# A change to a kernel

A Trainium2 kernel in raw Bass. Each change is traced through the code before it is run; then its result is given, and at the end why.

## The inputs

From the reference program:

~~~python
kernel_name = 'mk_adaln_ffn_d1_seqx_r4_3c47a5'
_drawn_inputs = setup_inputs
def setup_inputs(seed: int=0):
    np.random.seed(seed)
    _w = jnp.asarray
    def _rec_inputs():
        import jax
        import jax.numpy as jnp
        _rk = jax.random.key(seed)
        x = -7.109e-05 + 0.9999 * jax.random.normal(jax.random.fold_in(_rk, 1), (64, 64, 1024), jnp.float32)
        _lenS = 64 - jax.random.randint(jax.random.fold_in(_rk, 7), (64,), 0, max(1, 64 // 4) + 1, jnp.int32)
        _lenS2 = 64 - jax.random.randint(jax.random.fold_in(_rk, 8), (64,), 0, max(1, 64 // 4) + 1, jnp.int32)
        itok_B_0_15 = jax.random.randint(jax.random.fold_in(_rk, 11), (64,), 0, 16, jnp.int32)
        return (x, itok_B_0_15)
    x, itok_B_0_15 = _rec_inputs()
    def _L0_cond_setup():
        import jax, jax.numpy as jnp
        import numpy as np
        NUM_CONDITIONS = 16
        IN_CH = 64
        OUT_CH = 64
        B = 64
        T = 1024
        key = jax.random.key(seed)
        k_x, k_w, k_c = jax.random.split(key, 3)
        x = jax.random.normal(k_x, (B, IN_CH, T), dtype=jnp.float32)
        bound = float(np.sqrt(6.0 / IN_CH))
        weights = jax.random.uniform(k_w, (NUM_CONDITIONS, IN_CH, OUT_CH), dtype=jnp.float32, minval=-bound, maxval=bound)
        condition = jax.random.randint(k_c, (B,), 0, NUM_CONDITIONS, dtype=jnp.int64)
        return {'x': x, 'weights': weights, 'condition': condition}
    _L0_cond_all = _L0_cond_setup()
    _L0_cond_in = {k: v for k, v in _L0_cond_all.items() if k in ('weights',)}
    del _L0_cond_all
    def _L0_ffn_setup():
        import jax, jax.numpy as jnp
        import numpy as np
        import math
        B, S, IN, OUT = (4, 512, 1024, 1024)
        E, R, K = (8, 64, 128)
        SCALE = 64.0 / 64.0
        MULTIPLIER = 1.0
        key = jax.random.key(seed)
        ks = jax.random.split(key, 6)
        return {'x': jax.random.normal(ks[0], (B, S, IN), jnp.float32), 'W_org': jax.random.normal(ks[1], (OUT, IN), jnp.float32) * 0.02, 'lora_down': jax.random.normal(ks[2], (E, IN, R), jnp.float32) * 0.02, 'lora_up': jax.random.normal(ks[3], (E, R, OUT), jnp.float32) * 0.02, 'lora_keys': jax.random.normal(ks[4], (E, K), jnp.float32), 'Wq': jax.random.normal(ks[5], (K, IN), jnp.float32) * 0.02}
    _L0_ffn_all = _L0_ffn_setup()
    _L0_ffn_in = {k: v for k, v in _L0_ffn_all.items() if k in ('W_org', 'lora_down', 'lora_up', 'lora_keys', 'Wq')}
    del _L0_ffn_all
    return {'x': x, 'itok_B_0_15': itok_B_0_15, 'L0_cond_weights': _L0_cond_in['weights'], 'L0_ffn_W_org': _L0_ffn_in['W_org'], 'L0_ffn_lora_down': _L0_ffn_in['lora_down'], 'L0_ffn_lora_up': _L0_ffn_in['lora_up'], 'L0_ffn_lora_keys': _L0_ffn_in['lora_keys'], 'L0_ffn_Wq': _L0_ffn_in['Wq']}
def setup_inputs(seed=0):
    import zlib
    import numpy as np
    out = dict(_drawn_inputs(seed))
    spreads = {}
    factors = {'L0_ffn_lora_keys': 8.0, 'L0_ffn_Wq': 8.0}
    for name, (base, spread) in spreads.items():
        noise = np.random.default_rng([zlib.crc32(name.encode()), seed]).standard_normal(out[name].shape)
        drawn = base * np.exp(spread * noise) if base else spread * noise
        out[name] = jnp.asarray(drawn.astype(out[name].dtype))
    for name, factor in factors.items():
        out[name] = (out[name] * factor).astype(out[name].dtype)
    return out
~~~

## The kernel

This version passes the check below. Parts that the changes do not touch are left out, as marked.

~~~python
from contextlib import ExitStack
import concourse.bass as bass
from concourse import mybir
P = 128
F32 = mybir.dt.float32
F32R = mybir.dt.float32r
I32 = mybir.dt.int32
ALU = mybir.AluOpType
ACT = mybir.ActivationFunctionType
AX = mybir.AxisListType
PASSES = ((0, 0), (1, 0), (0, 1))
P1, P2, P6, P7, P5, P3, P4 = range(7)
NS = 7
SLOT = {P1: 0, P2: 1, P7: 2, P3: 3, P5: 4, P6: 5, P4: 6}
QB = 32
def adaln_ffn(
    nc: bass.Bass,
    x: bass.AP,
    cond: bass.AP,
    cond_w: bass.AP,
    w_org: bass.AP,
    lora_down: bass.AP,
# ... lines 23 to 26 left out
):
    B, C, IN = x.shape
    NCOND = cond_w.shape[0]
    OUT = w_org.shape[0]
    E, _, R = lora_down.shape
    K = wq.shape[0]
    ER = E * R
    BT = P // C
    T = B // BT
    NQ = T // 4
    NP = T // 2
    KC = IN // P
    EC = ER // P
    OC = OUT // P
    N = 512
    BQ = 4 * BT
    DP = 4
    EP = E // DP
# ... lines 45 to 47 left out
    out_rows = out.rearrange("(j a) (d h) s -> j h (a d) s", a=4, h=2)
# ... lines 49 to 53 left out
    y_dram = nc.dram_tensor("y_dram", [NP, P, KC, 2, P], F32, kind="Internal").ap()
    t_dram = nc.dram_tensor("t_dram", [NS, P, 4, N], F32, kind="Internal").ap()
    r_dram = nc.dram_tensor("r_dram", [NP, P, 4, N], F32, kind="Internal").ap()
    BASE = 16512
    with ExitStack() as ctx:
        def at(name, offset, shape, dt=F32):
            return nc.alloc_sbuf_tensor_at(name, shape, dt, offset=BASE + offset)
        def psum(name, shape):
            return ctx.enter_context(nc.psum_tensor(name, shape, F32))
        def sem(name):
            return ctx.enter_context(nc.semaphore(name))
# ... lines 65 to 79 left out
        tb = [[at(f"tb_{s}{n}", tb_at[n] + 8192 * m, [P, 4, N], F32R) for n in range(NS)] for m, s in enumerate("hl")]
# ... lines 81 to 83 left out
        ba = [[at(f"ba_{s}{n}", ba_at[n][m], [P, 4, P], F32R) for n in range(NS)] for m, s in enumerate("hl")]
# ... lines 85 to 90 left out
        blk = [at(f"blk_{n}", (182272, 190464, 16384)[n], [P, 4, N]) for n in range(3)]
        spot = [202752]
        def small(name, shape, dt=F32):
            size = 4
            for d in shape[1:]:
                size *= d
            offset = spot[0]
            spot[0] += -(-size // 32) * 32
            return at(name, offset, shape, dt)
# ... lines 100 to 120 left out
        h_ps = psum("h_ps", [P, 2, N])
        x_ps = psum("x_ps", [P, 2, N])
        w_ps = psum("w_ps", [P, 2, N])
# ... lines 124 to 145 left out
        out_stored = [sem(f"out_stored_{i}") for i in range(3)]
# ... lines 147 to 194 left out
        bs_ready = [sem(f"bs_ready_{n}") for n in range(4)]
        ba_hi = [sem(f"ba_hi_{n}") for n in range(NS)]
        ba_lo = [sem(f"ba_lo_{n}") for n in range(NS)]
        base_done = [sem(f"base_done_{n}") for n in range(NS)]
        b1_ready = sem("b1_ready")
        b2_ready = sem("b2_ready")
        b4_ready = sem("b4_ready")
        o11_ready = sem("o11_ready")
        o12_ready = sem("o12_ready")
        o21_ready = sem("o21_ready")
        o22_ready = sem("o22_ready")
        x_added = sem("x_added")
        def down_piece(s, n):
            return down[s][:, :, n * EP * R:(n + 1) * EP * R].rearrange("p k (a r) -> p a k r", a=EP)
        def raw_piece(n):
            return down_raw[n][:, :].rearrange("p (a k r) -> p a k r", a=EP, k=KC)
        def g_block(j, h, c):
            return g32[:, j % 2, 2 * c:2 * c + 2, :].rearrange(
                "p m (a h d) -> p m a h d", a=4, h=2)[:, :, :, h, :]
        def g_slot(s, n):
            return ga[s][:, n, :, :].rearrange("p m (a d) -> p m a d", a=4)
        def g_sum(n):
            return gs[:, n, :, :].rearrange("p m (a d) -> p m a d", a=4)
        def b_block(p, h, c):
            return yb[p % 2][c][:, :, :, :].rearrange(
                "p k i (b h d) -> p k (i b) h d", b=2, h=2)[:, :, :, h, :]
        def b_slot(s, n):
            return ba[s][n][:, :, :].rearrange("p k (a d) -> p k a d", a=4)
        def b_sum(n):
            return bs[n][:, :, :].rearrange("p k (a d) -> p k a d", a=4)
        FIRST = (0, 1, 2, 4, 6, 3, 5, 7)
        BY_DVE = (0, 2, 4, 6)
        BY_ACT = (1, 3, 5, 7)
        BEFORE = {6: 0, 3: 1, 5: 2, 7: 4, 8: 6, 9: 3}
        def made(n):
            return FIRST.index(n) + 1 if n < 8 else n + 1
        def tile_made(t):
            return max(made(2 * t), made(2 * t + 1))
        def cw_count(t):
            return BT * (t if t < 2 else t - 2)
        def table_of(which):
            return table[:, :, :].rearrange("c n (d h) -> c n h d", h=2)[:, bass.ds(which, 1), :, :]
        def copied(n):
            if n >= 8:
                return y_copied, n - 3
            if n in BY_DVE:
                return y_copied_dve, BY_DVE.index(n) + 1
            return y_copied, BY_ACT.index(n) + 1
        def y_bank(n):
            if n < 8:
                return (y_ps, w_ps)[n in (2, 4, 5, 7)][:, n not in (0, 6, 2, 5), :]
            return y_ps[:, n % 2, :]
        def down_half(s, n, r):
            return down_piece(s, n)[:, :, 4 * r:4 * r + 4, :]
        def raw_half(n, r):
            return raw_piece(n)[:, :, 4 * r:4 * r + 4, :]
        U11, U12 = up_raw[:, 0:2, 0, :], up_raw[:, 0:2, 1, :]
        U21, U22 = up_raw[:, 2:4, 0, :], up_raw[:, 2:4, 1, :]
        TU = {P1: U11, P2: U21, P3: U22, P6: U22, P7: U12, P5: U11, P4: U21}
        def pair(p):
            return (p + NP - 2) % NP
        block = ctx.enter_context(nc.Block())
        @block.sync
        def _(sp):
            def load_x(t):
                i = t % 4
                if t >= 4:
                    sp.wait_ge(y_done, tile_made(t - 4))
                sp.dma_start(x_sb[:, i, :], x_v[t, :, :]).then_inc(x_loaded[i], 16)
            def load_down(n):
                sp.dma_start(raw_piece(n).rearrange("p a k r -> p (a k) r"), down_v[n]).then_inc(down_loaded[n], 16)
            def load_up(n):
                sp.dma_start(up_raw[:, n, :, :].rearrange("p h s -> p (h s)"), up_v[n]).then_inc(up_loaded[n], 16)
            def store_y(n):
                t, r = n // 2, n % 2
                sp.wait_ge(*copied(n))
                sp.dma_start(y_dram[t // 2, :, 4 * r:4 * r + 4, t % 2, :],
                             y_full[:, n % 8, :, :]).then_inc(y_stored[n % 8], 16)
            def store_r(j, b, ready):
                sp.wait_ge(ready, j + 1)
                sp.dma_start(r_dram[j, :, b, :], blk[j % 2][:, b, :]).then_inc(blk_stored[j % 2], 16)
            def load_w(s):
                c, k = s // 2, s % 2
                if s >= 1:
                    sp.wait_ge(w_turned, s)
                for h in range(2):
                    sp.dma_start(w_raw[:, h, :, :],
                                 org_v[c + 4 * h].rearrange("p (a f) -> p a f", a=2)[:, :, 2 * P * k:2 * P * (k + 1)]
                                 ).then_inc(w_loaded, 16)
            def store_t(s):
                c, k = s // 2, s % 2
                sp.wait_ge(t_sum, 4 * (s + 1))
                for i in range(2):
                    sp.dma_start(t_dram[:, :, 2 * k + i, c * P:(c + 1) * P].rearrange("n p f -> p n f"),
                                 st[s % 2][:, :, i, :]).then_inc(blk_stored[s % 2], 16)
            def load_t(n):
                sp.dma_start(tb_f[n][:, :, :].rearrange("p k f -> p (k f)"),
                             t_dram[SLOT[n]].rearrange("p k f -> p (k f)")).then_inc(t_loaded[n], 16)
            def load_yb(p, c):
                for n in range(4 * pair(p), 4 * pair(p) + 4):
                    sp.wait_ge(y_stored[n % 8], 16 * (n // 8 + 1))
                sp.dma_start(yb[p % 2][c][:, :, :, :].rearrange("p k i n -> p (k i n)"),
                             y_dram[pair(p), :, 4 * c:4 * c + 4, :, :].rearrange("p k i n -> p (k i n)")
                             ).then_inc(yb_loaded[p % 2], 16)
            def load_r(p):
                sp.dma_start(blk[p % 3][:, :, :].rearrange("p b s -> p (b s)"),
                             r_dram[pair(p), :, :, :].rearrange("p b s -> p (b s)")).then_inc(r_loaded[p % 3], 16)
            def load_xb(p, h):
                sp.dma_start(blkx[:, h, :, :].rearrange("p n s -> p (n s)"), x_rows[pair(p), h]).then_inc(xb_loaded[h], 16)
            def load_xz():
                sp.wait_ge(g_ready, EC * NQ)
                sp.dma_start(blkz[:, :, :, :].rearrange("p h n s -> p h (n s)"),
                             x_rows[pair(NP - 1)].rearrange("h q s -> q h s")).then_inc(xz_loaded, 16)
            def store_out(p, b, added):
                if p + 1 < NP:
                    sp.wait_ge(x_added, 4 * p + added)
                else:
                    sp.wait_ge((o11_ready, o12_ready, o21_ready, o22_ready)[b], NP)
                h, n = b // 2, b % 2
                sp.dma_start(out_rows[pair(p), h][:, n * N:(n + 1) * N], blk[p % 3][:, b, :]).then_inc(out_stored[p % 3], 16)
            def load_down_half(n, r, done):
                for e in range(EP):
                    sp.dma_start(raw_half(n, r)[:, e, :, :],
                                 lora_down[EP * n + e].rearrange("(k p) r -> p k r", k=KC)[:, 4 * r:4 * r + 4, :]
                                 ).then_inc(done, 16)
            sp.dma_start(x_sb[:, 0, 0:4 * P], x_v[0, :, 0:4 * P]).then_inc(x_loaded[0], 16)
            sp.dma_start(table[:, :, :], table_v).then_inc(table_loaded, 16)
            sp.dma_start(x_sb[:, 0, 4 * P:8 * P], x_v[0, :, 4 * P:8 * P]).then_inc(x_rest_loaded, 16)
            for t in range(1, 4):
                load_x(t)
            load_down_half(0, 0, down_loaded[0])
            load_down_half(1, 0, down_loaded[1])
            load_down_half(0, 1, down_rest_loaded)
            load_down_half(1, 1, down_rest_loaded)
            sp.dma_start(wq_raw[:, :], wq).then_inc(wq_loaded, 16)
            load_x(4)
            store_y(0)
            store_y(1)
            load_down(2)
            load_down(3)
            load_x(5)
            store_y(2)
# ... lines 337 to 348 left out
            for q in range(NQ - 1):
# ... lines 350 to 353 left out
                for m in range(4):
                    store_y(n + 2 * m)
                    store_y(n + 2 * m + 1)
                    if q < NQ - 2:
                        load_x(t + 4 + m)
                    if 1 <= q <= 4 and m == 1:
                        if q < 4:
                            load_w(2 * q)
                        store_t(2 * q - 2)
                    if 1 <= q <= 4 and m == 2:
                        store_t(2 * q - 1)
                if q == NQ - 2:
                    sp.wait_ge(y_done, 2 * T)
                    for i in range(2):
                        sp.wait_ge(blk_stored[i], 64 * q + 128)
                    load_t(P2)
                for j in (j0, j1):
                    store_r(j, 0, c11_ready)
                    store_r(j, 3, c22_ready)
                    store_r(j, 1, c12_ready)
                    store_r(j, 2, c21_ready)
            load_yb(0, 0)
            for r in range(2):
                sp.wait_ge(y_lo[r], T)
# ... lines 378 to 382 left out
            load_t(P6)
            load_t(P7)
            for n in (P1, P2, P4):
                sp.wait_ge(ga_hi[n], NP - 1)
                sp.wait_ge(ga_lo[n], NP - 1)
            for n in range(4):
                sp.wait_ge(s_ready[n], NP - 1)
            load_yb(0, 1)
            load_t(P5)
            load_t(P3)
            sp.wait_ge(up_done[P6], NP)
            sp.wait_ge(up_done[P7], NP)
            load_t(P4)
            sp.wait_ge(up_done[P4], NP)
            load_yb(1, 0)
            load_yb(1, 1)
            load_xb(0, 0)
            load_xb(0, 1)
            for i in range(2):
                sp.wait_ge(blk_stored[i], 64 * (NQ - 1) + 128)
            load_r(2)
            for p in range(NP):
                store_out(p, 0, 1)
                store_out(p, 3, 2)
                if p + 2 < NP:
                    if p >= 1:
                        sp.wait_ge(out_stored[(p - 1) % 3], 64 * ((p - 1) // 3 + 1))
                        load_r(p + 2)
                    for n in (P1, P2, P4):
                        sp.wait_ge(ba_hi[n], p + 1)
                        sp.wait_ge(ba_lo[n], p + 1)
                    for n in range(4):
                        sp.wait_ge(bs_ready[n], p + 1)
                    load_yb(p + 2, 0)
                    load_yb(p + 2, 1)
                store_out(p, 1, 3)
                if p + 2 < NP:
                    load_xb(p + 1, 0)
                store_out(p, 2, 4)
                if p + 2 < NP:
                    load_xb(p + 1, 1)
                if p == NP - 4:
                    load_xz()
            for i in range(3):
                sp.wait_ge(out_stored[i], 64 * ((NP - 1 - i) // 3 + 1))
        @block.gpsimd
        def _(pool):
            def split_y(t):
                pool.wait_ge(y_hi[1], t + 1)
                pool.tensor_tensor(yq[1][:, 4:8, t * P:(t + 1) * P], y_full[:, 2 * t + 1, :, :],
                                   yq[0][:, 4:8, t * P:(t + 1) * P], ALU.subtract).then_inc(y_lo[1], 1)
            def rows_of(t):
                return [pool.value_load(cond_sb[0:1, BT * t + b:BT * t + b + 1], min_val=0, max_val=NCOND - 1)
                        for b in range(BT)]
            def turn_cw(t, rows):
                if t >= 3:
                    pool.wait_ge(y_done, tile_made(t - 3))
                for b in range(BT):
                    pool.wait_ge(cw_ready, cw_count(t) + b)
                    pool.tensor_copy(cws[b * C:(b + 1) * C, t % 3, b:b + 1, :, :], table_of(rows[b])).then_inc(cw_ready, 1)
            def add_xz(b):
                p = NP - 1
                pool.wait_ge(r_loaded[p % 3], 16 * ((p - 2) // 3 + 1))
                pool.wait_ge(xz_loaded, 16)
                pool.tensor_tensor(blk[p % 3][:, b, :], blk[p % 3][:, b, :], blkz[:, b // 2, b % 2, :],
                                   ALU.add).then_inc(xz_added, 1)
            def add_x(p, b, ready):
                h, n = b // 2, b % 2
                pool.wait_ge(ready, p + 1)
                pool.wait_ge(xb_loaded[h], 16 * (p + 1))
                pool.tensor_tensor(blk[p % 3][:, b, :], blk[p % 3][:, b, :], blkx[:, h, n, :],
                                   ALU.add).then_inc(x_added, 1)
            pool.memset(cws[:, :, :, :, :], 0.0).then_inc(first_steps, 1)
            pool.memset(ident[:, :], 0.0).then_inc(first_steps, 1)
            pool.memset(ones_r[:, :].bitcast(F32), 1.0).then_inc(first_steps, 1)
            pool.wait_ge(first_steps, 2)
            pool.affine_select(out=ident[:, :], in_=ident[:, :], compare_op=ALU.not_equal, fill=1.0,
                               base=0, pattern=[[-1, P]], channel_multiplier=1).then_inc(first_steps, 1)
            pool.wait_ge(cond_loaded, 16)
            rows_0 = rows_of(0)
            rows_1 = rows_of(1)
            pool.wait_ge(first_steps, 4)
            pool.wait_ge(table_loaded, 16)
            turn_cw(0, rows_0)
            turn_cw(1, rows_1)
            rows_4 = rows_of(4)
            rows_5 = rows_of(5)
            pool.wait_ge(cw_ready, cw_count(4))
            turn_cw(4, rows_4)
            pool.wait_ge(cw_ready, cw_count(5))
            for t in range(3):
                split_y(t)
            pool.wait_ge(y_lo[1], 3)
            turn_cw(5, rows_5)
            pool.wait_ge(cw_ready, cw_count(6))
            split_y(3)
            pool.wait_ge(y_lo[1], 4)
            for q in range(NQ - 1):
                for m in range(2 if q == 0 else 0, 4):
                    turn_cw(4 * (q + 1) + m, rows_of(4 * (q + 1) + m))
            for p in range(NP - 1):
                add_x(p, 0, o11_ready)
                if p == NP - 2:
                    add_xz(0)
                    add_xz(2)
                add_x(p, 3, o22_ready)
                if p == NP - 2:
                    add_xz(3)
                    add_xz(1)
                add_x(p, 1, o12_ready)
                add_x(p, 2, o21_ready)
        @block.scalar
        def _(act):
            def copy(dst, src, done):
                nc.scalar.activation(dst, src, ACT.Copy).then_inc(done, 1)
            def rows_of(t):
                return [act.value_load(cond_sb[0:1, BT * t + b:BT * t + b + 1], min_val=0, max_val=NCOND - 1)
                        for b in range(BT)]
            def turn_cw(t, rows):
                for b in range(BT):
                    copy(cws[b * C:(b + 1) * C, t % 3, b:b + 1, :, :], table_of(rows[b]), cw_by_act)
            def copy_y(n):
                t, r = n // 2, n % 2
                act.wait_ge(y_done, made(n))
                if n >= 8:
                    act.wait_ge(y_summed, max(n - 7, 8))
                    act.wait_ge(y_lo[r], t - 3)
                    act.wait_ge(y_stored[n % 8], 16 * (n // 8))
                copy(y_full[:, n % 8, :, :], y_bank(n).rearrange("p (k n) -> p k n", k=4), y_copied)
            def split_y(n):
                t, r = n // 2, n % 2
                i = t % 4
                if n in BY_DVE:
                    act.wait_ge(y_done, made(n))
                    copy(yq[0][:, 0:4, i * P:(i + 1) * P], y_bank(n).rearrange("p (k n) -> p k n", k=4), y_hi[0])
                    return
                act.wait_ge(*copied(n))
                if n >= 8:
                    act.wait_ge(*((h_part, n // 8) if r == 0 else (h_done, EC * (n // 8))))
                copy(yq[0][:, 4 * r:4 * r + 4, i * P:(i + 1) * P], y_full[:, n % 8, :, :], y_hi[r])
            def split_down(n):
                act.wait_ge(down_loaded[n], 16)
                copy(down_piece(0, n), raw_piece(n), down_hi)
            def split_down_half(n, r):
                if r == 0:
                    act.wait_ge(down_loaded[n], 16 * EP)
                else:
                    act.wait_ge(down_rest_loaded, 16 * 2 * EP)
                copy(down_half(0, n, r), raw_half(n, r), down_hi)
            def split_z(q):
                act.wait_ge(z_ready, q + 1)
                copy(zs[:, 0, :], z[:, :], z_hi)
            def exps(q):
                act.wait_ge(sdiff_ready, q + 1)
                nc.scalar.activation(sexp[:, :, :], sdiff[:, :, :], ACT.Exp,
                                     scale=1.0 / (C * float(K) ** 0.5)).then_inc(sexp_ready, 1)
            def hi_block(j, n, h, c):
                act.wait_ge(g_ready, EC * (j // 2) + 2 * c + 2)
                if j == 0 and n == P1:
                    act.wait_ge(down_lo[2], 1)
                    act.wait_ge(down_lo[3], 1)
                if j >= 1:
                    act.wait_ge(up_done[n], j)
                copy(g_slot(0, n), g_block(j, h, c), ga_hi[n])
            def hi_sum(j, n, s):
                act.wait_ge(s_ready[s], j + 1)
                if j >= 1:
                    act.wait_ge(up_done[n], j)
                copy(g_slot(0, n), g_sum(s), ga_hi[n])
            def take_r(j, b, after, ready):
                act.wait_ge(up_done[after], j + 1)
                if j < 2:
                    value = 6 + j
                    act.wait_ge(tu_hi, value)
                    act.wait_ge(tu_lo, value)
                else:
                    act.wait_ge(blk_stored[j % 2], 64 * (j // 2) + 32 * min(j // 2, 4))
                copy(blk[j % 2][:, b, :], x_ps[:, j % 2, :], ready)
            def split_up(n, value):
                act.wait_ge(tu_sum, value)
                copy(tu[0][:, n, :, :], TU[n], tu_hi)
            def split_t(n, part=slice(0, 4)):
                act.wait_ge(t_loaded[n], 16)
                copy(tb[0][n][:, part, :], tb_f[n][:, part, :], tb_hi)
            def spread_w(s, half):
                i = s % 2
                act.wait_ge(w_turned, s + 1)
                for b in (2 * half, 2 * half + 1):
                    for f in range(4):
                        copy(st[i][QB * f:QB * (f + 1), 0:4, :, QB * b:QB * (b + 1)].rearrange("p n k f -> p (n k) f"),
                             wt[i][QB * b:QB * (b + 1), :, QB * f:QB * (f + 1)], w_copied)
            def b_hi_block(p, n, h, c):
                act.wait_ge(yb_loaded[p % 2], 32 * (p // 2 + 1))
                if p >= 1:
                    act.wait_ge(base_done[n], p)
                copy(b_slot(0, n), b_block(p, h, c), ba_hi[n])
            def b_hi_sum(p, n, s):
                act.wait_ge(bs_ready[s], p + 1)
                if p >= 1:
                    act.wait_ge(base_done[n], p)
                copy(b_slot(0, n), b_sum(s), ba_hi[n])
            act.dma_start(cond_sb[:, :], cond_v).then_inc(cond_loaded, 16)
# ... lines 585 to 712 left out
            split_t(P7, slice(2, 4))
            act.wait_ge(up_done[P4], NP)
            b_hi_sum(0, P6, 1)
            split_t(P5)
# ... lines 717 to 733 left out
        def _(dve):
            def sub(dst, a, b, done):
                nc.vector.tensor_tensor(dst, a, b, ALU.subtract).then_inc(done, 1)
            def add(dst, a, b, done):
                nc.vector.tensor_tensor(dst, a, b, ALU.add).then_inc(done, 1)
            def copy_y(n):
                dve.wait_ge(y_hi[0], BY_DVE.index(n) + 1)
                nc.vector.tensor_copy(y_full[:, n % 8, :, :],
                                      y_bank(n).rearrange("p (k n) -> p k n", k=4)).then_inc(y_copied_dve, 1)
            def sum_y(n):
                t, r = n // 2, n % 2
                dve.wait_ge(*copied(n))
                if n >= 8:
                    dve.wait_ge(yg_ready, n // 8)
                nc.vector.tensor_reduce(ysum[:, 4 * r:4 * r + 4, BT * (t % 4):BT * (t % 4) + BT],
                                        y_full[:, n % 8, :, :].rearrange("p k (b d) -> p k b d", b=BT),
                                        AX.X, ALU.add).then_inc(y_summed, 1)
            def split_y(n):
                t, r = n // 2, n % 2
                i = t % 4
                dve.wait_ge(y_hi[r], t + 1)
                if n in BY_DVE:
                    sub(yq[1][:, 0:4, i * P:(i + 1) * P], y_bank(n).rearrange("p (k n) -> p k n", k=4),
                        yq[0][:, 0:4, i * P:(i + 1) * P], y_lo[0])
                    return
                sub(yq[1][:, 4 * r:4 * r + 4, i * P:(i + 1) * P], y_full[:, n % 8, :, :],
                    yq[0][:, 4 * r:4 * r + 4, i * P:(i + 1) * P], y_lo[r])
            def split_down(n):
                dve.wait_ge(down_loaded[n], 16)
                dve.wait_ge(down_hi, n + 3)
                sub(down_piece(1, n), raw_piece(n), down_piece(0, n), down_lo[n])
            def split_down_half(n, r):
                if r == 0:
                    dve.wait_ge(down_loaded[n], 16 * EP)
                else:
                    dve.wait_ge(down_rest_loaded, 16 * 2 * EP)
                dve.wait_ge(down_hi, 2 * r + n + 1)
                sub(down_half(1, n, r), raw_half(n, r), down_half(0, n, r), down_lo[n])
            def gate_sums(q):
# ... lines 773 to 785 left out
                nc.vector.tensor_reduce(z[:, :].rearrange("p (b e) -> p b e", b=BQ), yg[:, :, :, :], AX.X,
                                        ALU.add).then_inc(z_ready, 1)
            def split_z(q):
                dve.wait_ge(z_ready, q + 1)
                dve.wait_ge(z_hi, q + 1)
                sub(zs[:, 1, :], z[:, :], zs[:, 0, :], z_lo)
            def softmax_first(q):
                dve.wait_ge(scores_done, q + 1)
                nc.vector.tensor_reduce(ssb[:, :, :].rearrange("p b e -> p (b e)"),
                                        scores.rearrange("p (h n) -> p n h", h=2), AX.X,
                                        ALU.add).then_inc(scores_ready, 1)
                dve.wait_ge(scores_ready, q + 1)
                nc.vector.tensor_reduce(smax[:, :], ssb[:, :, :], AX.X, ALU.max).then_inc(soft_steps, 1)
                dve.wait_ge(soft_steps, 3 * q + 1)
                nc.vector.tensor_tensor(sdiff[:, :, :], ssb[:, :, :],
                                        smax[:, :].unsqueeze(2).to_broadcast([P, BQ, E]),
                                        ALU.subtract).then_inc(sdiff_ready, 1)
            def softmax_last(q):
                dve.wait_ge(sexp_ready, q + 1)
                nc.vector.tensor_reduce(ssum[:, :], sexp[:, :, :], AX.X, ALU.add).then_inc(soft_steps, 1)
                dve.wait_ge(soft_steps, 3 * q + 2)
                nc.vector.reciprocal(srec[:, :], ssum[:, :]).then_inc(soft_steps, 1)
                dve.wait_ge(soft_steps, 3 * q + 3)
                for e in range(2):
                    rows64 = slice(e * R, (e + 1) * R)
                    nc.vector.tensor_tensor(coef[rows64, :, :],
                                            sexp[rows64, :, :].rearrange("p b (m e) -> p m b e", e=2)[:, :, :, e],
                                            srec[rows64, :].unsqueeze(1).to_broadcast([R, EC, BQ]),
                                            ALU.mult).then_inc(coef_ready, 1)
# ... lines 815 to 828 left out
            def sum_1(j):
                dve.wait_ge(g_ready, EC * (j // 2) + 4)
                if j >= 1:
                    dve.wait_ge(ga_hi[P5], j)
                    dve.wait_ge(ga_lo[P5], j)
                add(g_sum(0), g_block(j, 1, 0), g_block(j, 1, 1), s_ready[0])
            def sum_2(j):
                dve.wait_ge(s_ready[0], j + 1)
                if j >= 1:
                    dve.wait_ge(ga_hi[P6], j)
                    dve.wait_ge(ga_lo[P6], j)
                    dve.wait_ge(s_ready[3], j)
                sub(g_sum(1), g_sum(0), g_block(j, 0, 0), s_ready[1])
            def sum_3(j):
                dve.wait_ge(g_ready, EC * (j // 2) + 2)
                if j >= 1:
                    dve.wait_ge(ga_hi[P7], j)
                    dve.wait_ge(ga_lo[P7], j)
                sub(g_sum(2), g_block(j, 0, 0), g_block(j, 1, 0), s_ready[2])
            def sum_4(j):
                dve.wait_ge(s_ready[1], j + 1)
                if j >= 1:
                    dve.wait_ge(ga_hi[P3], j)
                    dve.wait_ge(ga_lo[P3], j)
                sub(g_sum(3), g_block(j, 0, 1), g_sum(1), s_ready[3])
            def lo_block(j, n, h, c):
                dve.wait_ge(ga_hi[n], j + 1)
                dve.wait_ge(g_ready, EC * (j // 2) + 2 * c + 2)
                sub(g_slot(1, n), g_block(j, h, c), g_slot(0, n), ga_lo[n])
            def lo_sum(j, n, s):
                dve.wait_ge(ga_hi[n], j + 1)
                dve.wait_ge(s_ready[s], j + 1)
                sub(g_slot(1, n), g_sum(s), g_slot(0, n), ga_lo[n])
            def end_c11(j):
                dve.wait_ge(up_done[P2], j + 1)
                dve.wait_ge(r1_ready, j + 1)
                add(blk[j % 2][:, 0, :], w_ps[:, 0, :], blk[j % 2][:, 0, :], c11_ready)
            def end_c22(j):
                dve.wait_ge(up_done[P7], j + 1)
                dve.wait_ge(r4_ready, j + 1)
                add(blk[j % 2][:, 3, :], w_ps[:, 1, :], blk[j % 2][:, 3, :], c22_ready)
            def end_c21(j):
                dve.wait_ge(up_done[P4], j + 1)
                dve.wait_ge(r2_ready, j + 1)
                add(blk[j % 2][:, 2, :], w_ps[:, 1, :], blk[j % 2][:, 2, :], c21_ready)
            def split_up(n, value):
                dve.wait_ge(tu_hi, value)
                sub(tu[1][:, n, :, :], TU[n], tu[0][:, n, :, :], tu_lo)
            def split_t(n, value, part=slice(0, 4)):
                dve.wait_ge(tb_hi, value)
                sub(tb[1][n][:, part, :], tb_f[n][:, part, :], tb[0][n][:, part, :], tb_lo)
            def turn_w(s):
                q, i = s // 2 + 1, s % 2
                dve.wait_ge(w_loaded, 32 * (s + 1))
                dve.wait_ge(blk_stored[i], 64 * q + 32 * (q - 1))
                nc.vector.transpose(wt[i][:, :, :].rearrange("p n f -> p (n f)"),
                                    w_raw[:, :, :, :].rearrange("p h a f -> p (h a f)")).then_inc(w_turned, 1)
            def sum_w(s):
                i = s % 2
                def slot(n):
                    return st[i][:, SLOT[n], :, :]
                dve.wait_ge(w_copied, 16 * (s + 1))
                sub(slot(P5), slot(P7), slot(P1), t_sum)
                dve.wait_ge(t_sum, 4 * s + 1)
                sub(slot(P7), slot(P3), slot(P7), t_sum)
                sub(slot(P6), slot(P3), slot(P5), t_sum)
                dve.wait_ge(t_sum, 4 * s + 3)
                sub(slot(P4), slot(P2), slot(P6), t_sum)
            def b_sum_1(p):
                dve.wait_ge(yb_loaded[p % 2], 32 * (p // 2 + 1))
                if p == 0:
                    dve.wait_ge(up_done[P1], NP)
                else:
                    dve.wait_ge(ba_hi[P5], p)
                    dve.wait_ge(ba_lo[P5], p)
                add(b_sum(0), b_block(p, 1, 0), b_block(p, 1, 1), bs_ready[0])
            def b_sum_2(p):
                dve.wait_ge(bs_ready[0], p + 1)
                if p >= 1:
                    dve.wait_ge(ba_hi[P6], p)
                    dve.wait_ge(ba_lo[P6], p)
                    dve.wait_ge(bs_ready[3], p)
                sub(b_sum(1), b_sum(0), b_block(p, 0, 0), bs_ready[1])
            def b_sum_3(p):
                if p == 0:
                    dve.wait_ge(up_done[P2], NP)
                else:
                    dve.wait_ge(ba_hi[P7], p)
                    dve.wait_ge(ba_lo[P7], p)
                sub(b_sum(2), b_block(p, 0, 0), b_block(p, 1, 0), bs_ready[2])
            def b_sum_4(p):
                dve.wait_ge(bs_ready[1], p + 1)
                if p >= 1:
                    dve.wait_ge(ba_hi[P3], p)
                    dve.wait_ge(ba_lo[P3], p)
                sub(b_sum(3), b_block(p, 0, 1), b_sum(1), bs_ready[3])
            def b_lo_block(p, n, h, c):
                dve.wait_ge(ba_hi[n], p + 1)
                dve.wait_ge(yb_loaded[p % 2], 32 * (p // 2 + 1))
                sub(b_slot(1, n), b_block(p, h, c), b_slot(0, n), ba_lo[n])
            def b_lo_sum(p, n, s):
                dve.wait_ge(ba_hi[n], p + 1)
                dve.wait_ge(bs_ready[s], p + 1)
                sub(b_slot(1, n), b_sum(s), b_slot(0, n), ba_lo[n])
            def take_b(p, b, after, ready):
                dve.wait_ge(base_done[after], p + 1)
                if p < 2:
                    dve.wait_ge((c11_ready, c12_ready, c21_ready, c22_ready)[b], NP - 1 + p)
                elif p + 1 < NP:
                    dve.wait_ge(r_loaded[p % 3], 16 * ((p - 2) // 3 + 1))
                else:
                    dve.wait_ge(xz_added, (1, 4, 2, 3)[b])
                add(blk[p % 3][:, b, :], x_ps[:, p % 2, :], blk[p % 3][:, b, :], ready)
            def end_o11(p):
                dve.wait_ge(base_done[P2], p + 1)
                dve.wait_ge(b1_ready, p + 1)
                add(blk[p % 3][:, 0, :], w_ps[:, 0, :], blk[p % 3][:, 0, :], o11_ready)
            def end_o22(p):
                dve.wait_ge(base_done[P7], p + 1)
                dve.wait_ge(b4_ready, p + 1)
                add(blk[p % 3][:, 3, :], w_ps[:, 1, :], blk[p % 3][:, 3, :], o22_ready)
            def end_o21(p):
                dve.wait_ge(base_done[P4], p + 1)
                dve.wait_ge(b2_ready, p + 1)
                add(blk[p % 3][:, 2, :], w_ps[:, 1, :], blk[p % 3][:, 2, :], o21_ready)
            nc.vector.memset(gs[:, 0, 0, :], 0.0).then_inc(zero_ready, 1)
            dve.wait_ge(keys_turned, 1)
            nc.vector.tensor_copy(keys_t[:, :], keys_ps).then_inc(keys_ready, 1)
            split_y(0)
            copy_y(0)
            split_y(2)
            split_y(4)
            split_y(6)
            split_down_half(0, 0)
            copy_y(2)
            split_down_half(1, 0)
            copy_y(4)
            copy_y(6)
            for n in range(4):
                sum_y(n)
            split_down_half(0, 1)
            split_down_half(1, 1)
            for n in range(4, 8):
                sum_y(n)
            dve.wait_ge(gate_done, 1)
            nc.vector.tensor_copy(gate[:, :, :].rearrange("p e k -> p k e"), gate_ps).then_inc(gate_ready, 1)
            dve.wait_ge(gate_ready, 1)
            for q in range(NQ):
# ... lines 977 to 995 left out
                if more:
                    sum_y(n)
                    sum_y(n + 1)
                else:
                    split_t(P2, 1)
                if 1 <= q <= 4:
                    turn_w(2 * q - 1)
# ... lines 1003 to 1140 left out
        def _(pe):
            def make_y(n):
# ... lines 1143 to 1155 left out
                for k in range(4):
                    col = (4 * r + k) * P
                    mm = nc.tensor.matmul(y_bank(n)[:, k * P:(k + 1) * P], x_sb[:, i, col:col + P],
                                          cws[:, t % 3, :, :, :].rearrange("p b h d -> p (b h d)"),
                                          start=True, stop=True)
                mm.then_inc(y_done, 1)
            def make_h(q, a, r):
                bank = (x_ps, h_ps)[a]
# ... lines 1164 to 1171 left out
                for m in range(2):
                    if a == 1 and r == 0 and m == 1:
                        pe.wait_ge(scores_ready, q + 1)
                    if q == 0 and (a == 0 or r == 0):
                        pe.wait_ge(down_hi, m + 1 + (2 * r if a == 0 else 4))
                        if a > 0 or r > 0 or m > 0:
                            pe.wait_ge(down_lo[2 * a + m], r + 1)
# ... lines 1179 to 1196 left out
                    if r == 1:
                        mm.then_inc(h_done, 1)
                if a == 1 and r == 0:
                    mm.then_inc(h_part, 1)
            def make_gate():
                pe.wait_ge(keys_ready, 1)
                pe.wait_ge(wq_loaded, 16)
                for k in range(KC):
                    mm = nc.tensor.matmul(gate_ps[:, k, :], wq_raw[:, k * P:(k + 1) * P], keys_t[:, :],
                                          start=True, stop=True)
                mm.then_inc(gate_done, 1)
            def make_scores(q):
                pe.wait_ge(z_hi, q + 1)
                pe.wait_ge(z_lo, q + 1)
                if q >= 1:
                    pe.wait_ge(g_ready, EC * q)
                else:
                    pe.wait_ge(gate_ready, 1)
                nc.tensor.matmul(scores, ones_r[:, :], zs[:, :, :].rearrange("p h n -> p (h n)"),
                                 start=True, stop=True).then_inc(scores_done, 1)
            def up_product(j, n, bank, first, built):
                pe.wait_ge(ga_hi[n], j + 1)
                pe.wait_ge(ga_lo[n], j + 1)
                if j == 0:
                    pe.wait_ge(tu_hi, built)
                    pe.wait_ge(tu_lo, built)
                for e in range(2):
                    for i, (s, w) in enumerate(PASSES):
                        mm = nc.tensor.matmul(bank, ga[s][:, n, e, :], tu[w][:, n, e, :],
                                              start=(first and e == 0 and i == 0), stop=(e == 1 and i == 2),
                                              skip_group_check=True)
                mm.then_inc(up_done[n], 1)
            def up_1(j):
                if j >= 2:
                    pe.wait_ge(c12_ready, j - 1)
                up_product(j, P1, x_ps[:, j % 2, :], True, 1)
            def up_2(j):
                if j >= 1:
                    pe.wait_ge(c11_ready, j)
                up_product(j, P2, w_ps[:, 0, :], True, 2)
            def up_6(j):
                pe.wait_ge(r1_ready, j + 1)
                up_product(j, P6, x_ps[:, j % 2, :], False, 6)
            def up_7(j):
                if j >= 1:
                    pe.wait_ge(c21_ready, j)
                up_product(j, P7, w_ps[:, 1, :], True, 5)
            def up_5(j):
                pe.wait_ge(r2_ready, j + 1)
                up_product(j, P5, x_ps[:, j % 2, :], False, 4)
            def up_3(j):
                pe.wait_ge(r4_ready, j + 1)
                up_product(j, P3, x_ps[:, j % 2, :], False, 3)
            def up_4(j):
                pe.wait_ge(c22_ready, j + 1)
                up_product(j, P4, w_ps[:, 1, :], False, 7)
            def base_product(p, n, bank, first, built):
                pe.wait_ge(ba_hi[n], p + 1)
                pe.wait_ge(ba_lo[n], p + 1)
                if p == 0:
                    pe.wait_ge(tb_hi, built)
                    pe.wait_ge(tb_lo, built)
                for k in range(4):
                    for i, (s, w) in enumerate(PASSES):
                        mm = nc.tensor.matmul(bank, ba[s][n][:, k, :], tb[w][n][:, k, :],
                                              start=(first and k == 0 and i == 0), stop=(k == 3 and i == 2),
                                              skip_group_check=True)
                mm.then_inc(base_done[n], 1)
            def base_1(p):
                if p >= 2:
                    pe.wait_ge(o12_ready, p - 1)
                elif p == 0:
                    pe.wait_ge(c12_ready, NP - 1)
                else:
                    pe.wait_ge(c12_ready, NP)
                base_product(p, P1, x_ps[:, p % 2, :], True, 2)
            def base_2(p):
                if p >= 1:
                    pe.wait_ge(o11_ready, p)
                else:
                    pe.wait_ge(c11_ready, NP)
                base_product(p, P2, w_ps[:, 0, :], True, 2)
            def base_6(p):
                pe.wait_ge(b1_ready, p + 1)
                base_product(p, P6, x_ps[:, p % 2, :], False, 4)
            def base_7(p):
                if p >= 1:
                    pe.wait_ge(o21_ready, p)
                else:
                    pe.wait_ge(c21_ready, NP)
                base_product(p, P7, w_ps[:, 1, :], True, 6)
            def base_5(p):
                pe.wait_ge(b2_ready, p + 1)
                base_product(p, P5, x_ps[:, p % 2, :], False, 7)
            def base_3(p):
                pe.wait_ge(b4_ready, p + 1)
                base_product(p, P3, x_ps[:, p % 2, :], False, 8)
            def base_4(p):
                pe.wait_ge(o22_ready, p + 1)
                base_product(p, P4, w_ps[:, 1, :], False, 9)
            pe.wait_ge(zero_ready, 1)
            for n in range(12):
                nc.tensor.matmul(w_ps[:, 0, 0:P], gs[:, 0, 0, :], gs[:, 0, 0, :], start=True, stop=True)
            pe.wait_ge(first_steps, 4)
            pe.wait_ge(keys_loaded, 16)
            nc.tensor.transpose(keys_ps, keys_sb[:, :], ident[0:E, 0:E]).then_inc(keys_turned, 1)
            for n in FIRST[:6]:
                make_y(n)
            for q in range(NQ):
                j0, j1 = 2 * q, 2 * q + 1
                n = 8 * (q + 1)
                more = q < NQ - 1
                for a in range(2):
                    for r in range(2):
                        m = 2 * a + r
                        make_h(q, a, r)
                        if m == 0 and q == 0:
                            make_y(7)
                            make_gate()
                        if m == 1:
                            make_scores(q)
# ... lines 1318 to 1335 left out
            for p in range(NP):
                if p + 1 < NP:
# ... lines 1338 to 1341 left out
                    base_1(p + 1)
                else:
                    base_6(p)
                    base_2(p)
# ... lines 1346 to 1349 left out
_INS = ['x', 'itok_B_0_15', 'L0_cond_weights', 'L0_ffn_W_org', 'L0_ffn_lora_down', 'L0_ffn_lora_up',
        'L0_ffn_lora_keys', 'L0_ffn_Wq']
def kernel(**inputs):
# ... lines 1353 to 1358 left out
    for name in _INS:
        a = _np.ascontiguousarray(inputs[name])
        arrays[f"in_{name}_dram"] = a
        args.append(nc.dram_tensor(f"in_{name}_dram", a.shape, _mybir.dt.from_np(a.dtype), kind="ExternalInput").ap())
    shape = inputs['x'].shape
    args.append(nc.dram_tensor("out_0_dram", shape, _mybir.dt.float32, kind="ExternalOutput").ap())
# ... lines 1365 to 1368 left out
~~~

## The check

Each version is built for the chip and then run in the instruction-level simulator with its race detector on. The run must end, and the outputs must be finite and agree with the reference within bounds. A version can fail by a data race, a semaphore race, a deadlock, NaN or inf, wrong values, a read of memory that it has not written, or a refusal by the build. The simulator fills memory that was never written with NaN and refuses most reads of bytes that still belong to an earlier tile. The race detector takes semaphore waits and drains, with what follows from them, as order. Queue order serves between TensorE's matmuls and transposes, except in the row-tile case below; on another engine it does not order a compute instruction's write after an earlier compute instruction's read, whatever the distance. It also counts as data races, when nothing orders them, two engines on one PSUM bank and 32-partition quadrant, reads included; two matmuls from different row tiles of one tiling mode into one bank and quadrant; and two Pool instructions in which different Q7 cores both read or both write the same 16 partitions, the cores being counted from each operand's start partition. A wait on an engine's compute instruction covers its earlier compute instructions. Most reads of SBUF or PSUM bytes last written under another tensor's name are refused, padding included.

## Change 1, to the kernel above

~~~diff
--- before.py
+++ after.py
@@ -248,6 +248,8 @@
             return down_piece(s, n)[:, :, 4 * r:4 * r + 4, :]
         def raw_half(n, r):
             return raw_piece(n)[:, :, 4 * r:4 * r + 4, :]
+        def last_bank(part):
+            return (w_ps[:, 1, 0:N // 2], h_ps[:, 0, 0:N // 2])[part]
         U11, U12 = up_raw[:, 0:2, 0, :], up_raw[:, 0:2, 1, :]
         U21, U22 = up_raw[:, 2:4, 0, :], up_raw[:, 2:4, 1, :]
         TU = {P1: U11, P2: U21, P3: U22, P6: U22, P7: U12, P5: U11, P4: U21}
@@ -309,9 +311,15 @@
                 if p + 1 < NP:
                     sp.wait_ge(x_added, 4 * p + added)
                 else:
-                    sp.wait_ge((o11_ready, o12_ready, o21_ready, o22_ready)[b], NP)
+                    sp.wait_ge((o11_ready, o12_ready, o21_ready, o22_ready)[b], NP if b < 3 else NP + 1)
                 h, n = b // 2, b % 2
                 sp.dma_start(out_rows[pair(p), h][:, n * N:(n + 1) * N], blk[p % 3][:, b, :]).then_inc(out_stored[p % 3], 16)
+            def store_end(part):
+                p = NP - 1
+                lo = part * (N // 2)
+                sp.wait_ge(o21_ready, NP + part)
+                sp.dma_start(out_rows[pair(p), 1][:, lo:lo + N // 2],
+                             blk[p % 3][:, 2, lo:lo + N // 2]).then_inc(out_stored[p % 3], 16)
             def load_down_half(n, r, done):
                 for e in range(EP):
                     sp.dma_start(raw_half(n, r)[:, e, :, :],
@@ -401,30 +409,37 @@
             for i in range(2):
                 sp.wait_ge(blk_stored[i], 64 * (NQ - 1) + 128)
             load_r(2)
+            def refill_yb(p):
+                for n in (P1, P2, P4):
+                    sp.wait_ge(ba_hi[n], p + 1)
+                    sp.wait_ge(ba_lo[n], p + 1)
+                for n in range(4):
+                    sp.wait_ge(bs_ready[n], p + 1)
+                load_yb(p + 2, 0)
+                load_yb(p + 2, 1)
             for p in range(NP):
+                if p == 0:
+                    refill_yb(p)
                 store_out(p, 0, 1)
                 store_out(p, 3, 2)
-                if p + 2 < NP:
-                    if p >= 1:
-                        sp.wait_ge(out_stored[(p - 1) % 3], 64 * ((p - 1) // 3 + 1))
-                        load_r(p + 2)
-                    for n in (P1, P2, P4):
-                        sp.wait_ge(ba_hi[n], p + 1)
-                        sp.wait_ge(ba_lo[n], p + 1)
-                    for n in range(4):
-                        sp.wait_ge(bs_ready[n], p + 1)
-                    load_yb(p + 2, 0)
-                    load_yb(p + 2, 1)
+                if 1 <= p and p + 2 < NP:
+                    sp.wait_ge(out_stored[(p - 1) % 3], 64 * ((p - 1) // 3 + 1))
+                    load_r(p + 2)
+                    refill_yb(p)
                 store_out(p, 1, 3)
                 if p + 2 < NP:
                     load_xb(p + 1, 0)
-                store_out(p, 2, 4)
+                if p + 1 < NP:
+                    store_out(p, 2, 4)
+                else:
+                    store_end(0)
+                    store_end(1)
                 if p + 2 < NP:
                     load_xb(p + 1, 1)
                 if p == NP - 4:
                     load_xz()
             for i in range(3):
-                sp.wait_ge(out_stored[i], 64 * ((NP - 1 - i) // 3 + 1))
+                sp.wait_ge(out_stored[i], 64 * ((NP - 1 - i) // 3 + 1) + (16 if i == (NP - 1) % 3 else 0))
         @block.gpsimd
         def _(pool):
             def split_y(t):
@@ -481,14 +496,17 @@
                 for m in range(2 if q == 0 else 0, 4):
                     turn_cw(4 * (q + 1) + m, rows_of(4 * (q + 1) + m))
             for p in range(NP - 1):
-                add_x(p, 0, o11_ready)
+                if p == 0:
+                    pool.wait_ge(ba_lo[P5], 2)
                 if p == NP - 2:
+                    pool.wait_ge(ba_lo[P4], NP - 1)
                     add_xz(0)
                     add_xz(2)
-                add_x(p, 3, o22_ready)
-                if p == NP - 2:
                     add_xz(3)
                     add_xz(1)
+                    pool.wait_ge(ba_lo[P5], NP)
+                add_x(p, 0, o11_ready)
+                add_x(p, 3, o22_ready)
                 add_x(p, 1, o12_ready)
                 add_x(p, 2, o21_ready)
         @block.scalar
@@ -946,11 +964,24 @@
             def end_o22(p):
                 dve.wait_ge(base_done[P7], p + 1)
                 dve.wait_ge(b4_ready, p + 1)
-                add(blk[p % 3][:, 3, :], w_ps[:, 1, :], blk[p % 3][:, 3, :], o22_ready)
+                if p + 1 < NP:
+                    add(blk[p % 3][:, 3, :], w_ps[:, 1, :], blk[p % 3][:, 3, :], o22_ready)
+                    return
+                dve.wait_ge(base_done[P7], NP + 1)
+                for part in range(2):
+                    lo = part * (N // 2)
+                    add(blk[p % 3][:, 3, lo:lo + N // 2], last_bank(part), blk[p % 3][:, 3, lo:lo + N // 2], o22_ready)
             def end_o21(p):
                 dve.wait_ge(base_done[P4], p + 1)
                 dve.wait_ge(b2_ready, p + 1)
-                add(blk[p % 3][:, 2, :], w_ps[:, 1, :], blk[p % 3][:, 2, :], o21_ready)
+                if p + 1 < NP:
+                    add(blk[p % 3][:, 2, :], w_ps[:, 1, :], blk[p % 3][:, 2, :], o21_ready)
+                    return
+                for part in range(2):
+                    lo = part * (N // 2)
+                    dve.wait_ge(base_done[P4], NP + part)
+                    add(blk[p % 3][:, 2, lo:lo + N // 2], last_bank(part),
+                        blk[p % 3][:, 2, lo:lo + N // 2], o21_ready)
             nc.vector.memset(gs[:, 0, 0, :], 0.0).then_inc(zero_ready, 1)
             dve.wait_ge(keys_turned, 1)
             nc.vector.tensor_copy(keys_t[:, :], keys_ps).then_inc(keys_ready, 1)
@@ -1262,6 +1293,17 @@
                                               start=(first and k == 0 and i == 0), stop=(k == 3 and i == 2),
                                               skip_group_check=True)
                 mm.then_inc(base_done[n], 1)
+            def last_product(n, first):
+                pe.wait_ge(ba_hi[n], NP)
+                pe.wait_ge(ba_lo[n], NP)
+                for part in range(2):
+                    lo = part * (N // 2)
+                    for k in range(4):
+                        for i, (s, w) in enumerate(PASSES):
+                            mm = nc.tensor.matmul(last_bank(part), ba[s][n][:, k, :], tb[w][n][:, k, lo:lo + N // 2],
+                                                  start=(first and k == 0 and i == 0), stop=(k == 3 and i == 2),
+                                                  skip_group_check=True)
+                    mm.then_inc(base_done[n], 1)
             def base_1(p):
                 if p >= 2:
                     pe.wait_ge(o12_ready, p - 1)
@@ -1284,7 +1326,10 @@
                     pe.wait_ge(o21_ready, p)
                 else:
                     pe.wait_ge(c21_ready, NP)
-                base_product(p, P7, w_ps[:, 1, :], True, 6)
+                if p + 1 < NP:
+                    base_product(p, P7, w_ps[:, 1, :], True, 6)
+                else:
+                    last_product(P7, True)
             def base_5(p):
                 pe.wait_ge(b2_ready, p + 1)
                 base_product(p, P5, x_ps[:, p % 2, :], False, 7)
@@ -1292,8 +1337,11 @@
                 pe.wait_ge(b4_ready, p + 1)
                 base_product(p, P3, x_ps[:, p % 2, :], False, 8)
             def base_4(p):
-                pe.wait_ge(o22_ready, p + 1)
-                base_product(p, P4, w_ps[:, 1, :], False, 9)
+                pe.wait_ge(o22_ready, p + 1 if p + 1 < NP else NP + 1)
+                if p + 1 < NP:
+                    base_product(p, P4, w_ps[:, 1, :], False, 9)
+                else:
+                    last_product(P4, False)
             pe.wait_ge(zero_ready, 1)
             for n in range(12):
                 nc.tensor.matmul(w_ps[:, 0, 0:P], gs[:, 0, 0, :], gs[:, 0, 0, :], start=True, stop=True)
~~~

### Trace

1. Hunks in order.
- `last_bank` names w_ps bank 1 columns 0:256 and h_ps bank 0 columns 0:256.
- SP `store_out` at the last p waits on o22_ready up to NP + 1. `store_end` stores block 2 in two halves.
- `refill_yb` groups the old waits and loads. At p = 0 it now precedes the first stores.
- The final out_stored wait grows by 16 for one slot.
- Pool gets waits on ba_lo[P5] and ba_lo[P4], and all four `add_xz` now precede `add_x(14, ...)`.
- DVE `end_o22` and `end_o21` work in halves at p = 15.
- PE gets `last_product`, used by `base_7(15)` and `base_4(15)`.

2. Constants: C = 64, BT = 2, T = 32, NQ = 8, NP = 16, N = 512, KC = 8, EC = 4. The last p is 15, and 15 % 3 = 0.

3. Do the out_stored totals fit? Slot 0 serves p = 0, 3, 6, 9, 12 with four stores each, giving 320. At p = 15 it gets three `store_out` and two `store_end`, another 80, so 400. The wait is 64 * (15 // 3 + 1) + 16 = 400. Slots 1 and 2 have five p each: 320, and the waits give 64 * 5. The reuse wait at p = 13, `out_stored[0] >= 320`, is met only by p up to 12, since the p = 15 stores are issued later on SP.

4. o22_ready and o21_ready. Each gains 1 per p through 14, reaching 15, then two at p = 15: 16 and 17. `store_out(15, 3, 2)` waits for 17, so both halves of blk[0] block 3 are written. `store_end(0)` waits for 16 and takes columns 0:256. `store_end(1)` waits for 17 and takes 256:512. Only DVE increments either semaphore, so no other increment meets a wait early. The target `out_rows[13, 1]`, columns 0:512, is the old h = 1, n = 0 region. Correct.

5. base_done. `last_product(P7)` moves base_done[P7] to 16 and then 17, and P4 likewise. `end_o22` waits 16, then `base_done[P7], NP + 1`, before reading either bank. Nothing later needs the old final count of 16 exactly.

6. Values of the halves. Part 0 accumulates tb columns 0:256 in w_ps bank 1, part 1 columns 256:512 in h_ps bank 0. For P7, each part's first matmul has start, which clears that bank's bits only; the Trainium skill's PSUM page gives the zero region as the one 2 KiB bank holding the output, by quadrant. P4 runs with start False on the same columns, whose bits P7 set. PE's other products use x_ps and w_ps bank 0, so the partial sums survive. DVE adds `last_bank(part)` to the matching columns of blk.

7. Can a bank be shared by two engines at once? In `end_o22(15)` DVE reads w_ps bank 1 and h_ps bank 0. PE's next write to either is `base_4(15)`, held by `pe.wait_ge(o22_ready, ... NP + 1)`, so after both reads. In `end_o21(15)` DVE reads w_ps bank 1 after P4 count 16 while PE fills h_ps bank 0: different banks. The h_ps read waits for 17. P7's overwrite of w_ps bank 1 still waits for `o21_ready >= 15`.

8. Is h_ps free at `base_7(15)`? It last held products from `make_h`, read by the unseen scale_h. The g values reach g_ready, `hi_block` and `lo_block` wait for up to 32 at j = 14 and 15, and PE waits on ga_hi and ga_lo before the last up products. Those reads are therefore ordered before PE's later writes. No printed base-phase code before `base_7(15)` touches h_ps. DVE reads one PSUM and one SBUF operand, as before.

9. `refill_yb(0)` before the stores: yb slot 0 readers are blocks P1, P2, P4 and the four sums. All seven are waited at p + 1 = 1, so the overwrite by yb(2) stays ordered. None of these depends on x_added or on p = 0 stores. For p = 1 to 13 the position is the old one.

10. Pool's `ba_lo[P5] >= 2` at p = 0: could it close a cycle? It needs `b_lo_sum(1, P5, 0)`, hence base_5(0), yb(1) and bs_ready[0] = 2. yb(1) and r(2) are loaded before SP's loop, and yb(2) now precedes every x_added wait. The first things blocked by missing x_added are load_r(3) and yb(3). `take_b(3, ...)` needs base_1(3), which PE issues in iteration 2, after base_5(1), which itself needs ba_lo[P5] >= 2. So `take_b(3)` has to stand later on DVE. ACT's placement of blocks reading yb(3) is in omitted lines; nothing printed puts it earlier.

11. Pool at p = 14: `ba_lo[P4] >= 15` needs `b_lo_block(14, P4)`: yb(14), loaded by refill_yb(12), and base_4(13). Neither needs Pool's p = 14 work. Then `add_xz` needs r_loaded[0] = 80, from load_r(15) at SP p = 13, which waits on x_added 53 and 54, and load_xz at SP p = 12. Pool finished all p = 13 adds before, so x_added reaches 56. No wait points forward.

12. The question left is whether DVE puts `take_b(15, 0)`, waiting xz_added >= 1, before `b_lo_block(14, P4)`. That order is in omitted lines (1003 to 1140). On PE, base_4(14), which needs this ba_lo, belongs to iteration 14, while `base_6(15)`, which consumes b1_ready = 16, belongs to iteration 15. So the printed lines do not force the bad order.

13. Order of `add_xz` is 0, 2, 3, 1, and `take_b` waits xz_added at (1, 4, 2, 3)[b]: b0 at 1, b2 at 2, b3 at 3, b1 at 4. Agreement holds. `ba_lo[P5] >= 16` follows; it needs base_5(14), yb(15) from refill_yb(13) and possibly take_b(15), whose xz_added counts are all supplied by then. `add_x(14, ...)` works on blk[2], while p = 15 lives in blk[0], so the delay exposes nothing. PE at p = 15 waits on o-semaphores, and neither DVE nor PE waits on x_added. xb(14) was loaded during SP's p = 13.

14. blkx reuse: Pool's `add_x` order 0, 3, 1, 2 is kept, so `load_xb(p + 1, 0)` after x_added 4p + 3 follows both h = 0 readers, and `load_xb(p + 1, 1)` after 4p + 4 follows both h = 1 readers.

15. Weighing: no fault is found. The riskiest new access is the PE write of h_ps bank 0 with its DVE reads, closed by the g_ready to ga_lo chain, `dve.wait_ge(base_done[P7], NP + 1)` and the o22_ready wait of NP + 1. What remains is a possible deadlock from the new Pool waits against the unseen DVE order. The forecast is a pass.

Verdict before the run: it passes the check (chance of passing: 83 in 100).

### Result

The version passed the check. It also gave the right result on a Trainium2 chip.

## Why change 1 passed

A near version failed with a data race:

~~~text
PsumBankConflict: PSUM bank conflict (core 0): DVE READ(w_ps) and the earlier PE WRITE(w_ps) both use PSUM bank 7, partitions 0-31, and nothing orders them: the earlier instruction is PE instruction #3081 and engine DVE is only synchronized with PE instructions through #3069.
Prior Instruction I-10505 :  PE Matmult out=[dt.float32@w_ps_set+768:[[1024, 128], [1, 256]]] in=[dt.float32r@tb_l6_85_set+1792:[[2048, 128], [1, 256]], dt.float32r@ba_h6_99_set+384:[[512, 128], [1, 128]]] start_tensor_calc=False stop_tensor_calc=True tile_size=(128, 128) tile_position=(0, 0)  update:S[base_done_6]++1
[cut]
~~~

From that version to this one (the hunks that bear on the fault; one other is left out):

~~~diff
--- before.py
+++ after.py
@@ -249,4 +249,6 @@
         def raw_half(n, r):
             return raw_piece(n)[:, :, 4 * r:4 * r + 4, :]
+        def last_bank(part):
+            return (w_ps[:, 1, 0:N // 2], h_ps[:, 0, 0:N // 2])[part]
         U11, U12 = up_raw[:, 0:2, 0, :], up_raw[:, 0:2, 1, :]
         U21, U22 = up_raw[:, 2:4, 0, :], up_raw[:, 2:4, 1, :]
@@ -963,5 +965,11 @@
                 dve.wait_ge(base_done[P7], p + 1)
                 dve.wait_ge(b4_ready, p + 1)
-                add(blk[p % 3][:, 3, :], w_ps[:, 1, :], blk[p % 3][:, 3, :], o22_ready)
+                if p + 1 < NP:
+                    add(blk[p % 3][:, 3, :], w_ps[:, 1, :], blk[p % 3][:, 3, :], o22_ready)
+                    return
+                dve.wait_ge(base_done[P7], NP + 1)
+                for part in range(2):
+                    lo = part * (N // 2)
+                    add(blk[p % 3][:, 3, lo:lo + N // 2], last_bank(part), blk[p % 3][:, 3, lo:lo + N // 2], o22_ready)
             def end_o21(p):
                 dve.wait_ge(base_done[P4], p + 1)
@@ -973,5 +981,5 @@
                     lo = part * (N // 2)
                     dve.wait_ge(base_done[P4], NP + part)
-                    add(blk[p % 3][:, 2, lo:lo + N // 2], w_ps[:, 1, lo:lo + N // 2],
+                    add(blk[p % 3][:, 2, lo:lo + N // 2], last_bank(part),
                         blk[p % 3][:, 2, lo:lo + N // 2], o21_ready)
             nc.vector.memset(gs[:, 0, 0, :], 0.0).then_inc(zero_ready, 1)
@@ -1286,4 +1294,15 @@
                                               skip_group_check=True)
                 mm.then_inc(base_done[n], 1)
+            def last_product(n, first):
+                pe.wait_ge(ba_hi[n], NP)
+                pe.wait_ge(ba_lo[n], NP)
+                for part in range(2):
+                    lo = part * (N // 2)
+                    for k in range(4):
+                        for i, (s, w) in enumerate(PASSES):
+                            mm = nc.tensor.matmul(last_bank(part), ba[s][n][:, k, :], tb[w][n][:, k, lo:lo + N // 2],
+                                                  start=(first and k == 0 and i == 0), stop=(k == 3 and i == 2),
+                                                  skip_group_check=True)
+                    mm.then_inc(base_done[n], 1)
             def base_1(p):
                 if p >= 2:
@@ -1308,5 +1327,8 @@
                 else:
                     pe.wait_ge(c21_ready, NP)
-                base_product(p, P7, w_ps[:, 1, :], True, 6)
+                if p + 1 < NP:
+                    base_product(p, P7, w_ps[:, 1, :], True, 6)
+                else:
+                    last_product(P7, True)
             def base_5(p):
                 pe.wait_ge(b2_ready, p + 1)
@@ -1316,18 +1338,9 @@
                 base_product(p, P3, x_ps[:, p % 2, :], False, 8)
             def base_4(p):
-                pe.wait_ge(o22_ready, p + 1)
+                pe.wait_ge(o22_ready, p + 1 if p + 1 < NP else NP + 1)
                 if p + 1 < NP:
                     base_product(p, P4, w_ps[:, 1, :], False, 9)
-                    return
-                pe.wait_ge(ba_hi[P4], NP)
-                pe.wait_ge(ba_lo[P4], NP)
-                for part in range(2):
-                    lo = part * (N // 2)
-                    for k in range(4):
-                        for i, (s, w) in enumerate(PASSES):
-                            mm = nc.tensor.matmul(w_ps[:, 1, lo:lo + N // 2], ba[s][P4][:, k, :],
-                                                  tb[w][P4][:, k, lo:lo + N // 2],
-                                                  start=False, stop=(k == 3 and i == 2), skip_group_check=True)
-                    mm.then_inc(base_done[P4], 1)
+                else:
+                    last_product(P4, False)
             pe.wait_ge(zero_ready, 1)
             for n in range(12):
~~~

The easiest place to break is the last `end_o21`. DVE adds the first half of P4's product while PE is still writing the second.

In the near version both halves lay in `w_ps[:, 1, ...]`. Its message shows a PE write at `w_ps_set+768`: 768 is 512 + 256, so w_ps bank 1, columns 256:512, the second half, and it updates `base_done_6` (P4). DVE was synchronized only through #3069, which is 12 before #3081: one half of 4 × 3 matmuls. The DVE read is therefore `end_o21`'s part 0 after `dve.wait_ge(base_done[P4], NP + part)`. Disjoint columns do not help.

Rule, from the PSUM skill page and stated by the message: two engines must not be unordered on one bank and quadrant.

Here `last_bank(part)` returns `w_ps[:, 1, 0:N // 2]` or `h_ps[:, 0, 0:N // 2]`. P4's second half goes to another bank while DVE reads the first, and `end_o21` reads h_ps only after P4's count 17. P7 fills the same two places first. `base_4` waits `o22_ready` 17, so both `end_o22` reads precede P4's writes.

The trace in hindsight. The forecast was right, and step 7 decided it: "PE fills h_ps bank 0: different banks".

Step 10 is false in "the first things blocked by missing x_added are load_r(3) and yb(3)". SP's first such wait is `store_out(0, 0, 1)`, at x_added 1. Behind it, `load_xb(1, 0)` and `load_xb(1, 1)` come before `load_r(3)`. The step's conclusion survives.

Steps 10 and 12 lean on left-out PE, ACT and DVE order, and step 8 on scale_h, of which no line is printed. The pass settles these for the simulator: the Pool waits closed no cycle, and the h_ps write was ordered. The chip run, separately, gave the right result.

To carry over. When a PSUM result is split so that one engine drains the first part while TensorE writes the next, check that the parts lie in different banks (or quadrants), since disjoint columns of one bank still conflict. Check too that the earlier product filling the new bank, and its reader's semaphore counts, follow the split.
